# A change to a kernel

A Trainium2 kernel in raw Bass. Each change is traced through the code before it is run; then its result is given, and at the end why.

## The inputs

The reference program's inputs, by name, type and shape:

~~~text
x: float32 [4, 512, 128]
ctx_1024: float32 [4, 154, 128]
mask_1x1xSxS2_if1: int32 [1, 1, 512, 154]
L0_attn_Win: float32 [128, 256]
L0_attn_bin_: float32 [256]
L0_attn_Bp: float32 [256, 16]
L0_attn_Cp: float32 [16, 256]
L0_attn_Dp: float32 [256]
L0_attn_Wout: float32 [256, 128]
L0_attn_bout: float32 [128]
L0_xattn_Wq: float32 [128, 128]
L0_xattn_bq: float32 [128]
L0_xattn_Wk: float32 [128, 128]
L0_xattn_bk: float32 [128]
L0_xattn_Wv: float32 [128, 128]
L0_xattn_bv: float32 [128]
L0_xattn_Wo: float32 [128, 128]
L0_xattn_bo: float32 [128]
L0_ffn_router_w: float32 [8, 128]
L0_ffn_router_b: float32 [8]
L0_ffn_temperature: float32 [1]
L0_ffn_wg: float32 [8, 128, 256]
L0_ffn_wp: float32 [8, 128, 256]
L0_ffn_wo: float32 [8, 256, 128]
~~~

## The kernel

This version passes the check below. Parts that the changes do not touch are left out, as marked.

~~~python
from contextlib import ExitStack
import concourse.bass as bass
from concourse import mybir
P = 128
F32 = mybir.dt.float32
F32R = mybir.dt.float32r
BF16 = mybir.dt.bfloat16
I32 = mybir.dt.int32
ALU = mybir.AluOpType
ACT = mybir.ActivationFunctionType
AX = mybir.AxisListType
LN_EPS = 1e-5
# ... lines 13 to 16 left out
SINKHORN_ITERS = 3
MASKED = -float(2 ** 100)
def build_decoder(nc, x, ctx_seq, mask, Win, bin_, Bp, Cp, Dp, Wout, bout, Wq, bq, Wk, bk, Wv, bv,
                  Wo, bo, router_w, router_b, temperature, wg, wp, wo, out):
    NB, S, D = x.shape
    KEYS = ctx_seq.shape[1]
    INNER, STATE = Bp.shape
    E, _, FF = wg.shape
    H = 16
    DK = D // H
    T = S // P
    HI = INNER // P
    HF = FF // P
    K0 = P
    K1 = KEYS - K0
    Q = 32
    G = H // 4
    KPAD = K0 + Q
    PARTS = 3
    STACK = PARTS * PARTS * DK
    MROW = STACK
    DEEP = MROW + PARTS
    VC = Q
    QSCALE = float(DK) ** -0.5
    NBUF = 8
    LNS = ("mix", "att", "ffn")
    GB = 2
    GROUPS = NB // GB
    assert D == P and S == T * P and K1 <= Q and H * DK == D
    with ExitStack() as ctx:
        def sb(name, shape, dt=F32):
            return ctx.enter_context(nc.sbuf_tensor(name, shape, dt))
        def sem(name):
            return ctx.enter_context(nc.semaphore(name))
        def bank(name):
            return ctx.enter_context(nc.psum_tensor(name, [P, 512], F32))
        ident = sb("ident", [P, P])
        decay = sb("decay", [P, S])
# ... lines 55 to 77 left out
        wgp = [sb("wgp_hi", [P, 2, E, FF], F32R), sb("wgp_lo", [P, 2, E, FF], F32R)]
# ... lines 79 to 84 left out
        ctx_in = sb("ctx_in", [P, NB, 2, D])
# ... lines 86 to 88 left out
        xn = sb("xn", [P, T, D])
        xn_post = sb("xn_post", [P, T, D])
        act_in = [sb("act_hi", [P, S], F32R), sb("act_lo", [P, S], F32R)]
# ... lines 92 to 98 left out
        k_stack = [sb("k_stack%d" % i, [DEEP, H, KPAD], BF16) for i in range(2)]
        sig = sb("sig", [P, HI, S])
        xi_f = sb("xi_f", [P, HI, S])
        xi = [sb("xi_hi", [P, HI, S], F32R), sb("xi_lo", [P, HI, S], F32R)]
        mixT = sb("mixT", [P, S])
        x1 = sb("x1", [P, T, D])
        q_f = sb("q_f", [P, S])
        q_parts = sb("q_parts", [P, PARTS, S], BF16)
        nmax_mask = sb("nmax_mask", [P, T * KEYS])
        nmax = nmax_mask[:, 0:T * H].rearrange("p (t h) -> p t h", t=T)
        m_r = sb("m_r", [P, T, H])
        m_parts = sb("m_parts", [P, T, PARTS, H], BF16)
        mT = sb("mT", [PARTS * H, S], BF16)
# ... lines 112 to 119 stand in the diff
        x2 = sb("x2", [P, T, D])
        logit = sb("logit", [P, GROUPS, T, GB, E])
        route = {n: sb("route_" + n, [P, GROUPS, T, GB, E]) for n in
                 ("diff", "exp", "log", "gate", "norm", "over", "tie", "rank", "pick", "w")}
        rcol = {n: sb("rcol_" + n, [P, GROUPS, T, GB]) for n in ("max", "sum", "lse", "inv", "left", "kept", "kinv", "top")}
        top8 = sb("top8", [P, GROUPS, T, GB, 8])
        ecol = {n: sb("ecol_" + n, [GB * E, 1]) for n in ("nmax", "sum", "lse", "shift")}
# ... lines 127 to 133 stand in the diff
            setup_f[:, INNER + i * HI * D:INNER + (i + 1) * HI * D].rearrange("p (h d) -> p h d", h=HI)
            for i in range(3))
# ... lines 136 to 159 stand in the diff
             "mix_weights", "key_rows_of_ones", "segments_ready"))
        s_x = [sem("x_in_ready%d" % b) for b in range(NB)]
        (s_ctx, s_ctxT, s_chi, s_clo, s_vps, s_ksplit, s_v, s_kscr, s_kst) = (
            sem(n) for n in ("ctx_in_ready", "ctx_transposed", "ctx_hi", "ctx_lo",
                             "kv_product", "k_split", "v_ready", "k_parts_in_dram", "k_stack_ready"))
        s_stat, s_mv, s_veps, s_rstd, s_xn, s_tT, s_hi, s_lo = (
            {k: sem(k + "_" + n) for k in LNS}
# ... lines 167 to 169 left out
        s_cnT, s_cnhi, s_cnlo = (sem(n) for n in ("attn_transposed", "attn_hi_ready", "attn_lo_ready"))
        (s_win, s_eneg, s_eplus, s_lnp, s_sig, s_xi, s_xihi, s_xilo, s_mix, s_scan, s_mixT, s_mixtr, s_x1, s_x1b) = (
            sem(n) for n in ("win_product", "exp_neg_ready", "one_plus_exp", "log_ready", "sigmoid_ready", "xi_ready", "xi_hi", "xi_lo",
                             "mix_product", "scan_done", "mix_ready", "mix_transposed", "x1_ready", "x1_bias"))
        (s_qps, s_qsplit, s_qscr, s_qst, s_sa, s_red, s_msplit, s_mTp, s_mTc, s_mrow, s_sb, s_exp, s_pv,
         s_ctxc, s_ctxtr, s_rz, s_cn, s_yo, s_x2) = (
            sem(n) for n in ("q_product", "q_split", "q_parts_in_dram", "q_stack_ready", "scores_for_max",
                             "max_taken", "max_split", "max_transposed", "max_copied", "max_rows_ready",
                             "scores", "probs", "group_values", "group_copied", "group_transposed", "z_inverse", "attn_normed",
                             "out_product", "x2_ready"))
        (s_res, s_rps, s_logit, s_tm, s_tmexp, s_tmln, s_toE, s_em, s_emexp, s_emln, s_toT, s_gexp, s_route) = (
# ... lines 181 to 191 stand in the diff
            return pS[((NSA + NSB) * b + k) % len(pS)]
        def tokens_view(ps):
            return ps[:, 0:T * GB * E].rearrange("p (t b e) -> p t b e", t=T, b=GB)
        def f32(ap):
            return ap.bitcast(F32)
        def three_pass(eng, out_ap, lhs_hi, lhs_lo, rhs_hi, rhs_lo, start=True, stop=True):
            eng.matmul(out_ap, lhs_hi, rhs_hi, start=start, stop=False, skip_group_check=True)
            eng.matmul(out_ap, lhs_hi, rhs_lo, start=False, stop=False, skip_group_check=True)
            return eng.matmul(out_ap, lhs_lo, rhs_hi, start=False, stop=stop, skip_group_check=True)
        SA_UNITS = [(qt, hs) for qt in range(T) for hs in
                    ([0, 1, 2], [3, 4, 5], [6, 7, 8], [9, 10, 11], [12, 13], [14, 15])]
# ... lines 203 to 210 stand in the diff
        EXPERTS_AT = [17, 18, 19, 20, 21, 22, 23, 24]
        LAST_AT = [3, 3, 6, 6]
        QUERIES_AT = [0, 4, 4, 4, 7, 7, 8, 9, 10, 11, 11, 11]
        KV_AT = [15, 15, 17, 25, 26, 26, 26, 27]
        MIX_AT = [0, 0, 5, 9, 9, 9, 13, 13, 13, 13, 14, 14, 15, 15, 16, 15, 15, 16, 16,
# ... lines 216 to 224 stand in the diff
        TM_PER = SINKHORN_ITERS * TM_STEPS + 1
        EM_PER = SINKHORN_ITERS * EM_STEPS
        def mix_in(b):
            return [("norm_stats", b, "mix"), ("norm_scale", b, "mix"), ("norm", b, "mix"), ("norm_T", b, "mix"),
                    ("hi", b, "mix"), ("lo", b, "mix"), ("win", b, 0), ("exp_neg", b, 0), ("exp_neg", b, 1),
                    ("one_plus", b, 0), ("one_plus", b, 1), ("sigmoid", b, 0), ("sigmoid", b, 1), ("xi", b, 0),
                    ("xi", b, 1), ("xi_hi", b, 0), ("xi_lo", b, 0), ("xi_hi", b, 1), ("xi_lo", b, 1)]
# ... lines 232 to 241 left out
        def last_group(b):
            return [("weigh", b, G - 1), ("copy_group", b, G - 1), ("by_token", b, G - 1), ("attn_norm", b, G - 1)]
        def router(grp):
            steps = [("logits", grp, 0)]
            for it in range(SINKHORN_ITERS):
# ... lines 247 to 253 stand in the diff
                    ("hi", b, "ffn"), ("lo", b, "ffn"), ("residual", b, 0)]
        first = mix_in(0)
        WIN = first.index(("win", 0, 0))
        second = mix_in(1)
        WIN1 = WIN + 1
        STEPS = (first[:1] + [("setup_win", 0, 0)] + first[1:2] + [("ones", 0, 0)] + first[2:WIN + 1]
# ... lines 260 to 263 left out
        for b in range(NB):
# ... lines 265 to 273 left out
            def place(steps, at_slots):
                for step, slot in zip(steps, at_slots, strict=True):
                    slots[slot].append(step)
# ... lines 277 to 280 left out
            if b + 1 < NB:
                place(queries(b + 1), QUERIES_AT)
            if b > 0:
                place(post(b - 1), POST_AT)
            if b + 1 < NB:
                place(keys_values(b + 1), KV_AT)
            if b + 2 < NB:
                place(mix_in(b + 2) + mix_out(b + 2), MIX_AT)
# ... lines 289 to 309 stand in the diff
            sp.dma_start(res[:, 0, :, :], x[0].rearrange("(t p) d -> p t d", p=P)).then_inc(s_x[0], 16)
            sp.dma_start(win_raw, Win).then_inc(s_wwin, 16)
            sp.dma_start(bin_sb[:, :], bin_.rearrange("(h p) -> p h", p=P),
                         allow_slow_non_contiguous=True).then_inc(s_wwin, 16)
            sp.dma_start(ctx_in[:, :, 0, :], ctx_seq[:, 0:K0, :].rearrange("b k d -> k b d")).then_inc(s_ctx, 16)
            sp.dma_start(ctx_in[0:K1, :, 1, :], ctx_seq[:, K0:KEYS, :].rearrange("b k d -> k b d")).then_inc(s_ctx, 16)
            for n, w in enumerate((Wq, Wk, Wv, Wo)):
                sp.dma_start(proj_raw[:, n, :], w).then_inc(s_wproj, 16)
# ... lines 318 to 321 left out
            sp.dma_start(bp_sb[:, :, :], Bp.rearrange("(h p) n -> p h n", p=P)).then_inc(s_wmix, 16)
            sp.dma_start(dp_sb[:, :], Dp.rearrange("(h p) -> p h", p=P),
                         allow_slow_non_contiguous=True).then_inc(s_wmix, 16)
            sp.dma_start(rw_raw[:, :], router_w).then_inc(s_wmix, 16)
            sp.dma_start(bout_sb[:, :], bout.rearrange("(p o) -> p o", o=1)).then_inc(s_wsmall, 16)
            sp.dma_start(bq_sb[:, :], bq.rearrange("(p o) -> p o", o=1)).then_inc(s_wsmall, 16)
            sp.dma_start(bo_row[:, :], bo.partition_broadcast(P)).then_inc(s_wsmall, 16)
            sp.dma_start(rb_row[:, :], router_b.partition_broadcast(P)).then_inc(s_wsmall, 16)
# ... lines 330 to 335 stand in the diff
                        sp.dma_start(res[:, i, :, :], x[i].rearrange("(t p) d -> p t d", p=P)).then_inc(s_x[i], 16)
# ... lines 337 to 342 stand in the diff
                    for a in range(PARTS):
                        sp.dma_start(k_scr[b][a].rearrange("d h n -> h d n"), k_parts[:, a, :]).then_inc(s_kscr, 16)
                elif step == "k_fetch":
                    if b > 0:
                        sp.wait_ge(s_kst, 16 * PARTS * PARTS * b)
                    sp.wait_ge(s_kscr, 16 * PARTS * (b + 1))
                    if b >= 2:
                        sp.wait_ge(s_sb, NSB * (b - 1))
# ... lines 351 to 354 left out
                elif step == "q_park":
                    sp.wait_ge(s_qsplit, 5 * b + 5)
                    for p_ in range(PARTS):
                        sp.dma_start(q_scr[b][p_].rearrange("d h n -> h d n"), q_parts[:, p_, :]).then_inc(s_qscr, 16)
                elif step == "q_fetch":
                    if b > 0:
                        sp.wait_ge(s_qst, 16 * PARTS * b)
                    sp.wait_ge(s_qscr, 16 * PARTS * (b + 1))
                    if b >= 2:
                        sp.wait_ge(s_sb, NSB * (b - 1))
                    for a in range(PARTS):
# ... lines 366 to 380 stand in the diff
            pool.memset(ident[:, :], 1.0).then_inc(s_ones, 1)
            pool.wait_ge(s_ones, 1)
            pool.affine_select(out=ident[:, :], in_=ident[:, :], compare_op=ALU.is_equal, fill=0.0, base=0,
                               pattern=[[-1, P]], channel_multiplier=1).then_inc(s_ident, 1)
# ... lines 385 to 391 left out
            for step, b, n in STEPS:
                if step == "ones":
# ... lines 394 to 397 left out
                    done = 0
                    for value, places in ((1.0, ones), (0.0, zeros)):
                        for where in places:
                            pool.memset(where, value).then_inc(s_kones, 1)
                            done += 1
                            pool.wait_ge(s_kones, done)
                elif step == "split_experts":
                    pool.wait_ge(s_xsplit, n + 1)
                    w, e = divmod(n * EXPERT_STEP, E)
# ... lines 407 to 412 stand in the diff
                                       ).then_inc(s_veps[n], 1)
                    pool.wait_ge(s_veps[n], b + 1)
                    pool.tensor_tensor(ln[n]["rstd"][:, :], ln[n]["veps"][:, :], neghalf[:, :], ALU.pow
                                       ).then_inc(s_rstd[n], 1)
                    if n != "ffn":
                        pool.tensor_scalar(ln[n]["nmean"][:, :], ln[n]["mv"][:, :, 0], -1.0, None, ALU.mult
# ... lines 419 to 427 left out
                elif step == "x1_bias":
                    pool.wait_ge(s_x1, b + 1)
                    pool.tensor_tensor(res[:, b, :, :], x1[:, :, :], bo_row[:, :].unsqueeze(1).broadcast_to([P, T, D]),
                                       ALU.add).then_inc(s_x1b, 1)
                elif step == "residual":
                    pool.wait_ge(s_xn["ffn"], T * (b + 1))
                    pool.tensor_tensor(res[:, b, :, :], x2[:, :, :], xn_post[:, :, :], ALU.add).then_inc(s_res, 1)
        @block.scalar
        def _(act):
            act.add_instruction(mybir.InstLoadActFuncSet(name=nc.get_next_instruction_name(), act_func_set_id=6,
# ... lines 438 to 449 stand in the diff
                    act.copy(win[0][:, :], win_raw).then_inc(s_winhi, 1)
                    act.mul(nbin[:, :], bin_sb[:, :], -1.0).then_inc(s_const, 1)
                elif step == "setup_proj":
                    act.wait_ge(s_projT, 1)
                    act.copy(proj[0][:, :, :], pG[:, :].rearrange("p (n d) -> p n d", n=4)).then_inc(s_projhi, 1)
                elif step == "setup_mix":
                    act.wait_ge(s_cpT, 1)
                    act.copy(rwT[0][:, :], pC[:, HI * STATE:HI * STATE + E]).then_inc(s_rwhi, 1)
# ... lines 458 to 521 left out
                elif step == "copy_group":
                    act.wait_ge(s_pv, G * b + n + 1)
                    if G * b + n >= 2:
                        act.wait_ge(s_ctxtr, G * b + n - 1)
                    act.copy(ctxg[:, n % 2, :], pC[:, :]).then_inc(s_ctxc, 1)
# ... lines 527 to 534 stand in the diff
                                   ).then_inc(s_tmexp, 1)
                elif step == "expert_ln":
                    act.wait_ge(s_tm, TM_PER * b + TM_STEPS * n + 3 + 1)
                    act.activation(rcol["lse"][:, b, :, :], rcol["sum"][:, b, :, :], ACT.Ln).then_inc(s_tmln, 1)
# ... lines 539 to 544 stand in the diff
                    act.activation(ecol["lse"][:, :], ecol["sum"][:, :], ACT.Ln).then_inc(s_emln, 1)
                elif step == "gate_exp":
# ... lines 547 to 556 stand in the diff
            dve.memset(seg[:, :], 1.0)
            dve.memset(mbias_rem[:, :, :, :], 0.0).then_inc(s_seg, 1)
            dve.wait_ge(s_seg, 1)
            dve.memset(seg[:, :].rearrange("p (t e) -> p t e", e=E)[:, :, 0:1], 0.0)
            def split3(src, parts, done, at, steps=range(4)):
                for n in steps:
                    dve.wait_ge(done, at + n)
                    if n in (0, 2):
                        last = dve.tensor_copy(parts(n // 2), src)
                    elif n == 1:
                        last = dve.tensor_tensor(src, src, parts(0), ALU.subtract)
                    else:
                        last = dve.tensor_tensor(parts(2), src, parts(1), ALU.subtract)
# ... lines 570 to 593 stand in the diff
                def of(name):
                    return route[name][:, grp, :, :, :]
                def flat(name):
                    return of(name).rearrange("p t b e -> p (t b e)")
                def col(name):
                    return rcol[name][:, grp, :, :]
                def step(n, ins):
                    ins.then_inc(s_route, 1)
                    dve.wait_ge(s_route, ROUTE_STEPS * grp + n)
                if part == 0:
# ... lines 604 to 608 left out
                    for t in range(T):
                        for i in range(GB):
                            last = dve.max(top8[:, grp, t, i, :], route["norm"][:, grp, t, i, :])
# ... lines 612 to 617 left out
                    dve.tensor_reduce(col("left"), of("over"), AX.X, ALU.add)
# ... lines 619 to 629 left out
            for step, b, n in STEPS:
# ... lines 631 to 774 left out
                elif step == "attn_norm":
                    cols = pG[:, :].rearrange("p (t j v) -> p t j v", t=T, v=VC)
# ... lines 777 to 784 left out
                elif step == "attn_lo":
                    dve.wait_ge(s_cnhi, b + 1)
                    dve.tensor_tensor(act_post[1][:, :], pG[:, :], f32(act_post[0][:, :]), ALU.subtract
                                      ).then_inc(s_cnlo, 1)
                elif step == "x2":
                    dve.wait_ge(s_yo, b + 1)
                    dve.wait_ge(s_x1b, b + 1)
                    if b > 0:
# ... lines 793 to 804 stand in the diff
                                      rb_row[:, :].unsqueeze(1).unsqueeze(1).broadcast_to([P, T, GB, E]), ALU.add
                                      ).then_inc(s_logit, 1)
                    dve.wait_ge(s_logit, b + 1)
                    dve.tensor_scalar(route["norm"][:, b, :, :, :], logit[:, b, :, :, :], rtemp[:, 0:1], None,
                                      ALU.mult).then_inc(s_tm, 1)
                elif step == "expert_max":
                    done = TM_PER * b + TM_STEPS * n + 1
# ... lines 812 to 833 left out
                elif step == "token_log":
                    done = EM_PER * b + EM_STEPS * n
                    dve.wait_ge(s_em, done + 1)
                    dve.wait_ge(s_emln, SINKHORN_ITERS * b + n + 1)
                    dve.tensor_tensor(ecol["shift"][:, :], ecol["nmax"][:, :], ecol["lse"][:, :], ALU.subtract
                                      ).then_inc(s_em, 1)
                    dve.wait_ge(s_em, done + 2)
                    dve.tensor_scalar(elog, pByExpert[b][0:GB * E, :], ecol["shift"][:, 0:1], None, ALU.add
# ... lines 842 to 854 stand in the diff
            def transposes(dst, src):
                for t in range(T):
                    last = pe.transpose(dst[:, t * P:(t + 1) * P], src(t), ident[:, :])
                return last
            def bank_free(b, k):
                before = (NSA + NSB) * b + k - len(pS)
                if before >= 0:
                    row, k = divmod(before, NSA + NSB)
                    if k < NSA:
# ... lines 864 to 892 stand in the diff
                    for n in range(4):
                        last = pe.transpose(pG[:, n * D:(n + 1) * D], proj_raw[:, n, :], ident[:, :])
                    last.then_inc(s_projT, 1)
                elif step == "setup_mix":
                    pe.wait_ge(s_wmix, 16 * 5)
                    for h in range(HI):
# ... lines 899 to 901 left out
                elif step == "setup_mask":
# ... lines 903 to 906 left out
                    for t in range(T):
                        last = pe.transpose(pG_bf[:, t * P:(t + 1) * P], mbias[:, t, 0:K0], ident_bf[:, :])
                    last.then_inc(s_maskT, 1)
                    for t in range(T):
                        last = pe.transpose(pC_bf[:, t * P:(t + 1) * P],
# ... lines 912 to 954 left out
                elif step == "win":
# ... lines 956 to 962 left out
                    for h in range(HI):
                        cols = slice(h * P, (h + 1) * P)
                        three_pass(pe, pAB[h][:, :], win[0][:, cols], win[1][:, cols], act_in[0][:, :],
                                   act_in[1][:, :]).then_inc(s_win, 1)
                elif step == "mix_product":
                    pe.wait_ge(s_mixw, 1)
                    w, dst = ((wscan, pA), (wskip, pB))[n]
                    for h in range(HI):
                        pe.wait_ge(s_xihi, HI * b + HI)
                        pe.wait_ge(s_xilo, HI * b + h + 1)
                        last = three_pass(pe, dst[:, :], w[0][:, h, :], w[1][:, h, :], xi[0][:, h, :],
# ... lines 974 to 986 left out
                elif step == "scores_max":
# ... lines 988 to 993 left out
                    dst = score_bank(b, n)
                    for i, h in enumerate(hs):
                        pe.matmul(dst[:, i * KEYS:(i + 1) * KEYS], q_stack[b % 2][0:STACK, h, qt * P:(qt + 1) * P],
                                  k_stack[b % 2][0:STACK, h, 0:KEYS], start=(i == 0), stop=False,
                                  skip_group_check=True)
# ... lines 999 to 1001 left out
                elif step == "max_T":
                    pe.wait_ge(s_msplit, 4 * b + 4)
                    pe.wait_ge(s_clo, min(b + 2, NB))
                    for t in range(T):
                        last = pe.transpose(pT_bf[0:PARTS * H, t * P:(t + 1) * P],
                                            m_parts[:, t, :, :].rearrange("p a h -> p (a h)"), ident_bf[:, :])
                    last.then_inc(s_mTp, 1)
                elif step == "scores":
                    g, j = SB_UNITS[n]
                    if n == 0:
                        pe.wait_ge(s_mrow, 16 * PARTS * (b + 1))
                    bank_free(b, NSA + n)
                    dst = score_bank(b, NSA + n)
# ... lines 1015 to 1024 stand in the diff
                              ).then_inc(s_sb, 1)
                elif step == "weigh":
                    pe.wait_ge(s_exp, NSB * b + 5 * n + 5)
                    pe.wait_ge(s_v, b + 1)
                    if n > 0:
                        pe.wait_ge(s_ctxc, G * b + n)
                    elif b > 0:
                        pe.wait_ge(s_x2, b)
# ... lines 1033 to 1035 left out
                    for j in range(4):
                        last = pe.matmul(pC[Q * j:Q * (j + 1), :], v_main[:, b % 2, 4 * n + j, :],
                                         prob[:, (u0 + 1 + j) % NBUF, :], start=False, stop=True,
                                         skip_group_check=True)
# ... lines 1040 to 1052 left out
                elif step == "out_product":
# ... lines 1054 to 1056 left out
                    for t in range(T):
                        toks = slice(t * P, (t + 1) * P)
                        last = three_pass(pe, pC[:, toks], act_post[0][:, toks], act_post[1][:, toks],
                                          proj[0][:, 3, :], proj[1][:, 3, :], start=(t == 0))
                    last.then_inc(s_yo, 1)
                elif step == "logits":
# ... lines 1063 to 1068 left out
                    for t in range(T):
                        for i in range(GB):
                            toks = [half[:, GB * b + i, t * P:(t + 1) * P] for half in x3]
                            c0 = (t * GB + i) * E
                            last = three_pass(pe, pLogit[b][:, c0:c0 + E], toks[0], toks[1], rwT[0][:, :],
                                              rwT[1][:, :], start=(c0 == 0))
                    last.then_inc(s_rps, 1)
                elif step == "to_experts":
                    pe.wait_ge(s_tm, TM_PER * b + TM_STEPS * (n + 1) + 1)
                    for t in range(T):
                        last = pe.transpose(pByExpert[b][0:GB * E, t * P:(t + 1) * P],
                                            route["log"][:, b, t, :, :].rearrange("p b e -> p (b e)"), ident[:, :])
                    last.then_inc(s_toE, 1)
                elif step == "to_tokens":
                    pe.wait_ge(s_em, EM_PER * b + EM_STEPS * (n + 1))
                    for t in range(T):
# ... lines 1085 to 1109 stand in the diff
        "L0_ffn_wg", "L0_ffn_wp", "L0_ffn_wo"]
_OUTS = [((4, 512, 128), "float32")]
def kernel(**inputs):
# ... lines 1113 to 1118 left out
    for name in _INS:
        a = _np.ascontiguousarray(inputs[name])
        arrays[f"in_{name}_dram"] = a
        args.append(nc.dram_tensor(f"in_{name}_dram", a.shape, _mybir.dt.from_np(a.dtype), kind="ExternalInput").ap())
    for i, (shape, dtype) in enumerate(_OUTS):
        dt = _mybir.dt.from_np(_np.dtype(dtype))
        args.append(nc.dram_tensor(f"out_{i}_dram", shape, dt, kind="ExternalOutput").ap())
# ... lines 1126 to 1129 left out
~~~

## The check

Each version is built for the chip and then run in the instruction-level simulator with its race detector on. The run must end, and the outputs must be finite and agree with the reference within bounds. A version can fail by a data race, a semaphore race, a deadlock, NaN or inf, wrong values, a read of memory that it has not written, or a refusal by the build. The simulator fills memory that was never written with NaN and refuses most reads of bytes that still belong to an earlier tile.

## Change 1, to the kernel above

~~~diff
--- before.py
+++ after.py
@@ -112,8 +112,7 @@
         prob = sb("prob", [P, NBUF, S])
         wgp_raw = prob[:, 0:2 * E * FF // S, :].rearrange("p u n -> p (u n)").rearrange(
             "p (w e f) -> p w e f", w=2, e=E)
-        wo_sb = prob[:, 0:E * FF // S, :].rearrange("p u n -> p (u n)").rearrange(
-            "p (e h d) -> p e h d", e=E, h=HF)
+        wo_raw = ctx_in[:, :, :, :].rearrange("p b i d -> p (b i d)").rearrange("p (n m) -> p n m", n=2)
         ctxg = sb("ctxg", [P, 2, S])
         rz = sb("rz", [P, G, T, 4])
         cn = sb("cn", [P, T, D])
@@ -127,7 +126,7 @@
         w_gate = sb("w_gate", [P, T, NB, E])
         res = sb("res", [P, NB, T, D])
         x3 = [sb("x3_hi", [P, NB, S], F32R), sb("x3_lo", [P, NB, S], F32R)]
-        q_stack = [sb("q_stack%d" % i, [DEEP, H, S], BF16) for i in range(2)]
+        q_stack = [sb("q_stack%d" % i, [P, H, S], BF16) for i in range(2)]
         setup_f = ctxg[:, :, :].rearrange("p h n -> p (h n)")
         win_raw = setup_f[:, 0:INNER]
         wout_raw, wscan_f, wskip_f = (
@@ -136,24 +135,35 @@
         proj_raw = x2
         mask_sb = nmax_mask[:, 0:T * KEYS].bitcast(I32).rearrange("p (t k) -> p t k", t=T)
         elog, eexp = mixT[0:GB * E, :], q_f[0:GB * E, :]
-        relu = xi_f
-        hid = sig
+        N = E * HF
+        UNITS = NB * N
+        NHID = 3
+        gated = sig
+        hid = xi_f
+        hid_hi, hid_lo = ([xi[p][:, 0, :], xi[p][:, 1, :], act_in[p][:, :]] for p in range(2))
+        woP = [q_stack[0][:, p * E:(p + 1) * E, :].rearrange("p a n -> p (a n)").bitcast(F32R) for p in range(2)]
+        w_rows = q_f[0:GB * E, :]
+        w_wide = [x1[:, :, :].rearrange("p t d -> p (t d)"), decay[:, :], xn[:, :, :].rearrange("p t d -> p (t d)"),
+                  q_parts[:, 0:2, :].rearrange("p a n -> p (a n)").bitcast(F32)] + [prob[:, i, :] for i in range(4)]
+        out_T = cn
         pT, pA, pB, pS0, pS1, pS2, pC, pG = (bank(n) for n in ("pT", "pA", "pB", "pS0", "pS1", "pS2", "pC", "pG"))
         pAB = [pA, pB]
         pS = [pS0, pS1, pS2]
         KCOL, VCOL, RCOL = slice(0, KEYS), slice(2 * P, 3 * P), slice(3 * P, 4 * P)
         pLogit, pByExpert, pByToken = [pB, pC], [pA, pT], [pB, pG]
-        pGate, pUp, pO = [pA, pB], [pS0, pS1], pS2
+        pGate, pUp, pO = [pA, pB], [pS0, pS1], [pS2, pC]
+        pGateT = [pA, pT]
         pG_bf = pG[:, :].bitcast(BF16)
         pC_bf = pC[:, :].bitcast(BF16)
         pT_bf = pT[:, :].bitcast(BF16)
         k_scr = [nc.dram_tensor("k_scr%d" % b, [PARTS, DK, H, KPAD], BF16, kind="Internal").ap() for b in range(NB)]
+        w_scr = nc.dram_tensor("w_scr", [NB * E, S], F32, kind="Internal").ap()
         q_scr = [nc.dram_tensor("q_scr%d" % b, [PARTS, DK, H, S], BF16, kind="Internal").ap() for b in range(NB)]
         s_ones = sem("ones_ready")
-        (s_wwin, s_wmix, s_wsmall, s_wproj, s_wgp, s_wo, s_wo2, s_mask, s_zero, s_ident, s_identb, s_const,
+        (s_wwin, s_wmix, s_wsmall, s_wproj, s_wgp, s_mask, s_zero, s_ident, s_identb, s_const,
          s_bc, s_wsplit, s_xsplit, s_maskb, s_maskT, s_maskTc,
          s_nh, s_cpT, s_rwhi, s_projT, s_projhi, s_proj, s_winhi, s_winsplit, s_mixw, s_kones, s_seg) = (sem(n) for n in (
-             "w_win_in", "w_mix_in", "w_small_in", "w_proj_in", "w_gp_in", "w_o_in", "w_o_rest_in", "mask_in", "zeroed", "ident_ready",
+             "w_win_in", "w_mix_in", "w_small_in", "w_proj_in", "w_gp_in", "mask_in", "zeroed", "ident_ready",
              "ident_bf_ready", "const_ready", "bc_step",
              "w_split", "expert_split", "mask_bias", "mask_transposed", "mask_copied", "neghalf_ready",
              "small_transposed", "rw_hi", "proj_transposed", "proj_hi", "proj_split", "win_hi", "win_split",
@@ -181,11 +191,13 @@
             sem(n) for n in ("residual_ready", "router_product", "logits_ready", "expert_norm_step",
                              "expert_norm_exp", "expert_norm_log", "to_expert_rows", "token_norm_step",
                              "token_norm_exp", "token_norm_log", "to_token_rows", "gate_exp", "route_step"))
-        (s_gp, s_relu, s_up, s_hid, s_down, s_acc, s_out) = (
-            sem(n) for n in ("gate_product", "relu_ready", "up_product", "hidden_ready",
-                             "down_product", "acc_step", "stored"))
-        def at(b):
-            return bass.ds(b, 1)
+        (s_gp, s_gated, s_up, s_hid, s_hidhi, s_hidlo, s_down, s_outc, s_outT, s_add, s_out) = (
+            sem(n) for n in ("gate_product", "gated_ready", "up_product", "hidden_ready", "hidden_hi", "hidden_lo",
+                             "down_product", "out_copied", "out_transposed", "out_added", "stored"))
+        (s_wohi, s_wolo, s_gateT, s_wrow, s_wscr) = (
+            sem(n) for n in ("wo_hi", "wo_lo", "gates_transposed", "gate_rows", "gate_rows_in_dram"))
+        s_wo = [sem("w_o_in%d" % i) for i in range(2)]
+        s_wide = [sem("gate_row_everywhere%d" % i) for i in range(E)]
         def q_bank(b):
             return pA if b > 0 else pS2
         def score_bank(b, k):
@@ -203,8 +215,10 @@
         NSA = len(SA_UNITS)
         SB_UNITS = [(g, j) for g in range(G) for j in (None, 0, 1, 2, 3)]
         NSB = len(SB_UNITS)
-        AHEAD = 2
-        WO_FIRST = (NSB * (NB - 1) + NSB - 5) % NBUF * S // (HF * D)
+        LAG = 2
+        WO_STEP = 2
+        WO_STEPS = E // WO_STEP
+        WO_COLS = WO_STEP * HF * D
         N_SMALL = 5
         EXPERT_STEP = 2
         EXPERT_STEPS = 2 * E // EXPERT_STEP
@@ -216,9 +230,11 @@
                   19, 22, 24, 26, 27, 27, 28, 28]
         POST_AT = [12, 12, 14, 25, 26, 26, 26, 29, 33, 33, 33, 30]
         GROUP_AT = [6, 6, 9, 9]
-        LEFT_STEPS = [1, 1, 3, 2, 3, 3, 3] + SINKHORN_ITERS * [2, 2, 2, 2, 2] + [1, 1, 1, 1]
+        WO_AT = ([0, 0, 6, 9], [5, 8, 11, 14])
+        OUT_T_AFTER = 2
+        LEFT_STEPS = [1, 1, 3, 2, 3, 3, 3] + SINKHORN_ITERS * [2, 2, 2, 2, 2] + [1, 1, 1, 1, 1]
         ROUTER_AT = ([34, 35, 36, 37, 38, 39, 40, 41, 42, 44, 45],
-                     [0, 0, 1, 1, 2, 5, 5, 5, 7, 10, 10, 10, 11, 11, 12, 15, 15, 15, 17, 20, 20, 30, 32, 34])
+                     [0, 0, 1, 1, 2, 5, 5, 5, 7, 10, 10, 10, 11, 11, 12, 15, 15, 15, 17, 20, 20, 29, 30, 32, 34])
         TM_STEPS = 4
         EM_STEPS = 3
         ROUTE_STEPS = 12
@@ -247,7 +263,8 @@
                 steps += [(name, grp, it) for name in
                           ("expert_max", "expert_exp", "expert_sum", "expert_ln", "expert_log", "to_experts",
                            "token_max", "token_exp", "token_log", "to_tokens")]
-            return steps + [("gate_exp", grp, 0), ("gates", grp, 0), ("gates", grp, 1), ("gates", grp, 2)]
+            return steps + [("gate_exp", grp, 0), ("gates", grp, 0), ("gates", grp, 1), ("gates", grp, 2),
+                            ("gates_T", grp, 0)]
         def post(b):
             return [("attn_T", b, 0), ("attn_hi", b, 0), ("attn_lo", b, 0), ("out_product", b, 0), ("x2", b, 0),
                     ("norm_stats", b, "ffn"), ("norm_scale", b, "ffn"), ("norm", b, "ffn"), ("norm_T", b, "ffn"),
@@ -289,21 +306,28 @@
             if b == NB - 2:
                 place(router(0)[:len(ROUTER_AT[0])], ROUTER_AT[0])
             elif b == NB - 1:
+                place([("load_wo", 0, i) for i in range(WO_STEPS)], WO_AT[0])
+                place([("split_wo", 0, i) for i in range(WO_STEPS)], WO_AT[1])
                 place(router(0)[len(ROUTER_AT[0]):], ROUTER_AT[1])
             for g in range(G - 1):
                 place([("weigh", b, g), ("copy_group", b, g), ("by_token", b, g), ("attn_norm", b, g)],
                       [B0 + 5 * g + n for n in GROUP_AT])
             STEPS += [step for slot in slots for step in slot]
-        units = [(b, i) for b in range(GB) for i in range(E * HF)]
         rest = iter(last_group(NB - 1)[1:] + post(NB - 1) + router(1))
         left = [[next(rest) for _ in range(n)] for n in LEFT_STEPS]
-        STEPS += last_group(NB - 1)[:1] + [("expert_up", *units[0])]
-        for k, unit in enumerate(units):
-            if k + 1 < len(units):
-                STEPS.append(("expert_up", *units[k + 1]))
-            STEPS.append(("expert_down", *unit))
+        STEPS += last_group(NB - 1)[:1]
+        for u in range(UNITS + LAG):
+            if u < UNITS:
+                STEPS.append(("expert_up", *divmod(u, N)))
+            if u >= LAG:
+                STEPS.append(("expert_down", *divmod(u - LAG, N)))
+                if (u - LAG) % N == N - 1:
+                    STEPS.append(("out_copy", (u - LAG) // N, 0))
+            if u >= LAG + OUT_T_AFTER and (u - LAG - OUT_T_AFTER) % N == N - 1:
+                STEPS.append(("out_T", (u - LAG - OUT_T_AFTER) // N, 0))
             STEPS += left.pop(0) if left else []
-        STEPS += [step for steps in left for step in steps]
+        STEPS += [("out_T", NB - 1, 0)]
+        assert not left and next(rest, None) is None
         block = ctx.enter_context(nc.Block())
         @block.sync
         def _(sp):
@@ -330,6 +354,9 @@
             sp.dma_start(temp_sb[:, :], temperature.partition_broadcast(P)).then_inc(s_wsmall, 16)
             sp.dma_start(mask_sb, mask.rearrange("a c (t p) k -> p (a c t) k", p=P)).then_inc(s_mask, 16)
             sp.dma_start(res[:, 1, :, :], x[1].rearrange("(t p) d -> p t d", p=P)).then_inc(s_x[1], 16)
+            def fetch_gate(b, e):
+                sp.dma_start(w_wide[e], w_scr[E * b + e:E * b + e + 1, :].rearrange("o n -> (o n)").partition_broadcast(P)
+                             ).then_inc(s_wide[e], 16)
             for step, b, n in STEPS:
                 if step == "load_experts":
                     for i in range(2, NB):
@@ -337,6 +364,28 @@
                     sp.wait_ge(s_qst, 16 * PARTS)
                     sp.dma_start(wgp_raw[:, 0, :, :], wg.rearrange("e d f -> d e f")).then_inc(s_wgp, 16)
                     sp.dma_start(wgp_raw[:, 1, :, :], wp.rearrange("e d f -> d e f")).then_inc(s_wgp, 16)
+                elif step == "load_wo":
+                    if n == 0:
+                        sp.wait_ge(s_ctxT, NB)
+                    if n >= 2:
+                        sp.wait_ge(s_wolo, n - 1)
+                    sp.dma_start(wo_raw[:, n % 2, :].rearrange("p (e h d) -> p e h d", e=WO_STEP, h=HF),
+                                 wo[n * WO_STEP:(n + 1) * WO_STEP].rearrange("e (h p) d -> p e h d", p=P)
+                                 ).then_inc(s_wo[n % 2], 16)
+                elif step == "gates_T":
+                    sp.wait_ge(s_wrow, b + 1)
+                    sp.dma_start(w_scr[GB * E * b:GB * E * (b + 1), :], w_rows).then_inc(s_wscr, 16)
+                    if b == 0:
+                        sp.wait_ge(s_wscr, 16)
+                        sp.wait_ge(s_x1b, NB)
+                        sp.wait_ge(s_xn["att"], T * NB)
+                        sp.wait_ge(s_scan, NB)
+                        sp.wait_ge(s_tT["att"], NB)
+                        sp.wait_ge(s_qscr, 16 * PARTS * NB)
+                        for e in range(E):
+                            if e == 4:
+                                sp.wait_ge(s_pv, G * NB)
+                            fetch_gate(0, e)
                 elif step == "k_park":
                     sp.wait_ge(s_ksplit, 5 * b + 5)
                     sp.wait_ge(s_kones, 10)
@@ -366,15 +415,14 @@
                         rows = slice(a * PARTS * DK, (a + 1) * PARTS * DK)
                         sp.dma_start(q_stack[b % 2][rows, :, :], q_scr[b].rearrange("p d h n -> (p d) h n")
                                      ).then_inc(s_qst, 16)
-            sp.wait_ge(s_pv, G * NB - 1)
-            sp.dma_start(wo_sb[:, 0:WO_FIRST, :, :], wo[0:WO_FIRST].rearrange("e (h p) d -> p e h d", p=P)
-                         ).then_inc(s_wo, 16)
-            sp.wait_ge(s_pv, G * NB)
-            sp.dma_start(wo_sb[:, WO_FIRST:E, :, :], wo[WO_FIRST:E].rearrange("e (h p) d -> p e h d", p=P)
-                         ).then_inc(s_wo2, 16)
-            for b in range(NB):
-                sp.wait_ge(s_acc, AHEAD + T * E * (b + 1))
-                sp.dma_start(out[b].rearrange("(t p) d -> p t d", p=P), res[:, b, :, :]).then_inc(s_out, 16)
+                elif step == "out_T":
+                    sp.wait_ge(s_add, b + 1)
+                    sp.dma_start(out[b].rearrange("(t p) d -> p t d", p=P), res[:, b, :, :]).then_inc(s_out, 16)
+                elif step == "expert_down" and n % HF == HF - 1 and b + 1 < NB:
+                    e = n // HF
+                    sp.wait_ge(s_wscr, 16 * ((b + 1) // GB + 1))
+                    sp.wait_ge(s_gated, N * b + n + 1)
+                    fetch_gate(b + 1, e)
             sp.wait_ge(s_out, 16 * NB)
         @block.gpsimd
         def _(pool):
@@ -407,6 +455,16 @@
                     es = slice(e, e + EXPERT_STEP)
                     pool.tensor_tensor(wgp[1][:, w, es, :], wgp_raw[:, w, es, :], f32(wgp[0][:, w, es, :]),
                                        ALU.subtract).then_inc(s_wsplit, 1)
+                elif step == "split_wo":
+                    pool.wait_ge(s_wohi, n + 1)
+                    cols = slice(n * WO_COLS, (n + 1) * WO_COLS)
+                    pool.tensor_tensor(woP[1][:, cols], wo_raw[:, n % 2, :], f32(woP[0][:, cols]), ALU.subtract
+                                       ).then_inc(s_wolo, 1)
+                elif step == "expert_up":
+                    u = N * b + n
+                    pool.wait_ge(s_hidhi, u + 1)
+                    pool.tensor_tensor(hid_lo[u % NHID], hid[:, u % 2, :], f32(hid_hi[u % NHID]), ALU.subtract
+                                       ).then_inc(s_hidlo, 1)
                 elif step == "norm_scale":
                     pool.wait_ge(s_mv[n], T * (b + 1))
                     pool.tensor_scalar(ln[n]["veps"][:, :], ln[n]["mv"][:, :, 1], LN_EPS, None, ALU.add
@@ -438,12 +496,6 @@
                                                          ins=[], outs=[]))
             act.wait_ge(s_ident, 1)
             act.copy(ident_bf[:, :], ident[:, :]).then_inc(s_identb, 1)
-            act.sem_inc(s_relu, AHEAD)
-            def relu_of(b, i):
-                N = E * HF
-                act.wait_ge(s_gp, N * b + i + 1)
-                act.wait_ge(s_hid, AHEAD + N * b + i - 1)
-                act.activation(relu[:, i % 2, :], pGate[i % 2][:, :], ACT.Relu).then_inc(s_relu, 1)
             for step, b, n in STEPS:
                 if step == "setup_win":
                     act.wait_ge(s_wwin, 32)
@@ -527,8 +579,29 @@
                 elif step == "attn_hi":
                     act.wait_ge(s_cnT, b + 1)
                     act.copy(act_post[0][:, :], pG[:, :]).then_inc(s_cnhi, 1)
+                elif step == "split_wo":
+                    act.wait_ge(s_sb, NSB * (NB - 1))
+                    act.wait_ge(s_wo[n % 2], 16 * (n // 2 + 1))
+                    act.copy(woP[0][:, n * WO_COLS:(n + 1) * WO_COLS], wo_raw[:, n % 2, :]).then_inc(s_wohi, 1)
+                elif step == "gates_T":
+                    act.wait_ge(s_gateT, b + 1)
+                    act.copy(w_rows, pGateT[b][0:GB * E, :]).then_inc(s_wrow, 1)
                 elif step == "expert_up":
-                    relu_of(b, n)
+                    u = N * b + n
+                    act.wait_ge(s_hid, u + 1)
+                    if u >= NHID:
+                        act.wait_ge(s_down, u - NHID + 1)
+                    else:
+                        act.wait_ge(s_mix, 2 * NB)
+                        act.wait_ge(s_qps, NB)
+                    act.copy(hid_hi[u % NHID], hid[:, u % 2, :]).then_inc(s_hidhi, 1)
+                elif step == "out_copy":
+                    act.wait_ge(s_down, N * (b + 1))
+                    if b > 0:
+                        act.wait_ge(s_outT, b)
+                    else:
+                        act.wait_ge(s_cnT, NB)
+                    act.copy(out_T[:, :, :].rearrange("p t d -> p (t d)"), pO[b % 2][:, :]).then_inc(s_outc, 1)
                 elif step == "expert_exp":
                     act.wait_ge(s_tm, TM_PER * b + TM_STEPS * n + 2 + 1)
                     act.activation(route["exp"][:, b, :, :, :], route["diff"][:, b, :, :, :], ACT.Exp
@@ -539,6 +612,8 @@
                 elif step == "token_exp":
                     done = SINKHORN_ITERS * b + n
                     act.wait_ge(s_em, EM_PER * b + EM_STEPS * n + 1)
+                    if b > 0:
+                        act.wait_ge(s_wscr, 16 * b)
                     act.activation(eexp, pByExpert[b][0:GB * E, :], ACT.Exp, bias=ecol["nmax"][:, :],
                                    accum_out=ecol["sum"][:, :]).then_inc(s_emexp, 1)
                     act.wait_ge(s_emexp, done + 1)
@@ -547,10 +622,6 @@
                     act.wait_ge(s_toT, SINKHORN_ITERS * (b + 1))
                     act.activation(route["gate"][:, b, :, :, :], tokens_view(pByToken[b]), ACT.Exp
                                    ).then_inc(s_gexp, 1)
-            N = E * HF
-            with act.Fori(GB, NB) as b:
-                for i in range(N):
-                    relu_of(b, i)
         @block.vector
         def _(dve):
             dve.memset(decay[:, :], DECAY)
@@ -570,24 +641,6 @@
                     last.then_inc(done, 1)
             def normed(b, kind):
                 return {"mix": res[:, b, :, :], "att": x1[:, :, :], "ffn": x2[:, :, :]}[kind]
-            dve.sem_inc(s_hid, AHEAD)
-            dve.sem_inc(s_acc, AHEAD)
-            def hidden(b, i):
-                done = E * HF * b + i
-                dve.wait_ge(s_relu, AHEAD + done + 1)
-                dve.wait_ge(s_up, done + 1)
-                dve.wait_ge(s_down, AHEAD + done - 1)
-                dve.tensor_tensor(hid[:, i % 2, :], relu[:, i % 2, :], pUp[i % 2][:, :], ALU.mult).then_inc(s_hid, 1)
-            def gated_sum(b, e):
-                if isinstance(b, int) and e == 0:
-                    dve.wait_ge(s_res, b + 1)
-                dve.wait_ge(s_down, AHEAD + E * HF * b + HF * (e + 1))
-                if e > 0:
-                    dve.wait_ge(s_acc, AHEAD + T * (E * b + e))
-                for t in range(T):
-                    row = res[:, at(b), t, :].rearrange("p o d -> p (o d)")
-                    dve.scalar_tensor_tensor(out=row, in0=pO[:, t * D:(t + 1) * D], scalar=w_gate[:, t, at(b), e],
-                                             in1=row, op0=ALU.mult, op1=ALU.add).then_inc(s_acc, 1)
             def wide(col):
                 return col.unsqueeze(3).broadcast_to([P, T, GB, E])
             def gates(grp, part):
@@ -793,12 +846,25 @@
                         dve.wait_ge(s_res, b)
                     dve.tensor_tensor(x2[:, :, :], res[:, b, :, :], pC[:, :].rearrange("p (t d) -> p t d", t=T),
                                       ALU.add).then_inc(s_x2, 1)
-                elif step == "expert_down":
-                    hidden(b, n)
-                    if n >= HF and n % HF == 0:
-                        gated_sum(b, n // HF - 1)
-                    elif n == E * HF - 1:
-                        gated_sum(b, E - 1)
+                elif step == "expert_up":
+                    u = N * b + n
+                    dve.wait_ge(s_gp, u + 1)
+                    dve.wait_ge(s_wide[n // HF], 16 * (b + 1))
+                    if u == 0:
+                        dve.wait_ge(s_xilo, HI * NB)
+                    dve.scalar_tensor_tensor(out=gated[:, u % 2, :], in0=pGate[u % 2][:, :], scalar=0.0,
+                                             in1=w_wide[n // HF], op0=ALU.max, op1=ALU.mult).then_inc(s_gated, 1)
+                    dve.wait_ge(s_gated, u + 1)
+                    dve.wait_ge(s_up, u + 1)
+                    if u >= 2:
+                        dve.wait_ge(s_hidlo, u - 1)
+                    dve.tensor_tensor(hid[:, u % 2, :], gated[:, u % 2, :], pUp[u % 2][:, :], ALU.mult
+                                      ).then_inc(s_hid, 1)
+                elif step == "out_T":
+                    dve.wait_ge(s_outT, b + 1)
+                    dve.wait_ge(s_res, b + 1)
+                    dve.tensor_tensor(res[:, b, :, :], res[:, b, :, :],
+                                      pO[b % 2][:, :].rearrange("p (t d) -> p t d", t=T), ALU.add).then_inc(s_add, 1)
                 elif step == "logits":
                     dve.wait_ge(s_rps, b + 1)
                     dve.tensor_tensor(logit[:, b, :, :, :], tokens_view(pLogit[b]),
@@ -842,13 +908,6 @@
                                       ).then_inc(s_em, 1)
                 elif step == "gates":
                     gates(b, n)
-            dve.wait_ge(s_res, NB)
-            with dve.Fori(GB, NB) as b:
-                for i in range(E * HF):
-                    hidden(b, i)
-                    if i >= HF and i % HF == 0:
-                        gated_sum(b, i // HF - 1)
-                gated_sum(b, E - 1)
         @block.tensor
         def _(pe):
             pe.wait_ge(s_ident, 1)
@@ -864,29 +923,34 @@
                         pe.wait_ge(s_red, NSA * row + k + 1)
                     else:
                         pe.wait_ge(s_exp, NSB * row + k - NSA + 1)
-            pe.sem_inc(s_down, AHEAD)
-            def up(b, i):
-                N = E * HF
-                e, hf = divmod(i, HF)
+            def up(b, n):
+                u = N * b + n
+                e, hf = divmod(n, HF)
                 cols = slice(hf * P, (hf + 1) * P)
-                x3_b = [half[:, at(b), :].rearrange("p o n -> p (o n)") for half in x3]
-                pe.wait_ge(s_relu, AHEAD + N * b + i - 1)
-                three_pass(pe, pGate[i % 2][:, :], wgp[0][:, 0, e, cols], wgp[1][:, 0, e, cols], x3_b[0], x3_b[1]
+                x3_b = [half[:, b, :] for half in x3]
+                if u >= 2:
+                    pe.wait_ge(s_gated, u - 1)
+                three_pass(pe, pGate[u % 2][:, :], wgp[0][:, 0, e, cols], wgp[1][:, 0, e, cols], x3_b[0], x3_b[1]
                            ).then_inc(s_gp, 1)
-                pe.wait_ge(s_hid, AHEAD + N * b + i - 1)
-                three_pass(pe, pUp[i % 2][:, :], wgp[0][:, 1, e, cols], wgp[1][:, 1, e, cols], x3_b[0], x3_b[1]
+                if u >= 2:
+                    pe.wait_ge(s_hid, u - 1)
+                three_pass(pe, pUp[u % 2][:, :], wgp[0][:, 1, e, cols], wgp[1][:, 1, e, cols], x3_b[0], x3_b[1]
                            ).then_inc(s_up, 1)
-            def down(b, i):
-                N = E * HF
-                e, hf = divmod(i, HF)
-                pe.wait_ge(s_hid, AHEAD + N * b + i + 1)
-                if hf == 0:
-                    pe.wait_ge(s_acc, AHEAD + T * (E * b + e))
-                for t in range(T):
-                    toks = slice(t * P, (t + 1) * P)
-                    last = pe.matmul(pO[:, toks], hid[:, i % 2, toks], wo_sb[:, e, hf, :],
-                                     start=(hf == 0 and t == 0), stop=(hf == HF - 1), skip_group_check=True)
-                last.then_inc(s_down, 1)
+            def down(b, n):
+                u = N * b + n
+                w_hi, w_lo = (half[:, n * D:(n + 1) * D] for half in woP)
+                ps = pO[b % 2][:, :]
+                pe.wait_ge(s_hidhi, u + 1)
+                if n == 0 and b >= 2:
+                    pe.wait_ge(s_add, b - 1)
+                elif n == 0 and b == 1:
+                    pe.wait_ge(s_x2, NB)
+                    pe.wait_ge(s_logit, GROUPS)
+                pe.matmul(ps, w_hi, hid_hi[u % NHID], start=(n == 0), stop=False, skip_group_check=True)
+                pe.matmul(ps, w_lo, hid_hi[u % NHID], start=False, stop=False, skip_group_check=True)
+                pe.wait_ge(s_hidlo, u + 1)
+                pe.matmul(ps, w_hi, hid_lo[u % NHID], start=False, stop=(n == N - 1), skip_group_check=True
+                          ).then_inc(s_down, 1)
             for step, b, n in STEPS:
                 if step == "setup_proj":
                     pe.wait_ge(s_wproj, 16 * 6)
@@ -1015,10 +1079,10 @@
                     if j is None:
                         for c in range(4):
                             pe.matmul(dst[Q * c:Q * (c + 1), :], k_stack[b % 2][:, 4 * g + c, K0:KPAD],
-                                      q_stack[b % 2][:, 4 * g + c, :], start=True, stop=False, skip_group_check=True)
+                                      q_stack[b % 2][0:DEEP, 4 * g + c, :], start=True, stop=False, skip_group_check=True)
                         bias = mbiasT_rem
                     else:
-                        pe.matmul(dst[:, :], k_stack[b % 2][:, 4 * g + j, 0:K0], q_stack[b % 2][:, 4 * g + j, :],
+                        pe.matmul(dst[:, :], k_stack[b % 2][:, 4 * g + j, 0:K0], q_stack[b % 2][0:DEEP, 4 * g + j, :],
                                   start=True, stop=False, skip_group_check=True)
                         bias = mbiasT
                     pe.matmul(dst[:, :], ident_bf[:, :], bias[:, :], start=False, stop=True, skip_group_check=True
@@ -1085,25 +1149,27 @@
                         last = pe.transpose(pByToken[b][:, t * GB * E:(t + 1) * GB * E], elog[:, t * P:(t + 1) * P],
                                             ident[0:GB * E, 0:GB * E])
                     last.then_inc(s_toT, 1)
+                elif step == "gates_T":
+                    pe.wait_ge(s_route, ROUTE_STEPS * (b + 1))
+                    for t in range(T):
+                        last = pe.transpose(pGateT[b][0:GB * E, t * P:(t + 1) * P],
+                                            w_gate[:, t, b * GB:(b + 1) * GB, :].rearrange("p b e -> p (b e)"),
+                                            ident[:, :])
+                    last.then_inc(s_gateT, 1)
                 elif step == "expert_up":
                     if (b, n) == (0, 0):
                         pe.wait_ge(s_wsplit, EXPERT_STEPS)
                         pe.wait_ge(s_exp, NSB * NB)
+                        pe.wait_ge(s_wrow, 1)
                         pe.wait_ge(s_toT, SINKHORN_ITERS)
                     up(b, n)
                 elif step == "expert_down":
                     if (b, n) == (0, 0):
-                        pe.wait_ge(s_wo, 16)
-                        pe.wait_ge(s_wo2, 16)
+                        pe.wait_ge(s_wolo, WO_STEPS)
                     down(b, n)
-            pe.wait_ge(s_route, ROUTE_STEPS * GROUPS)
-            N = E * HF
-            with pe.Fori(GB, NB) as b:
-                up(b, 0)
-                for i in range(N):
-                    if i + 1 < N:
-                        up(b, i + 1)
-                    down(b, i)
+                elif step == "out_T":
+                    pe.wait_ge(s_outc, b + 1)
+                    transposes(pO[b % 2], lambda t: out_T[:, t, :]).then_inc(s_outT, 1)
 _INS = ["x", "ctx_1024", "mask_1x1xSxS2_if1", "L0_attn_Win", "L0_attn_bin_", "L0_attn_Bp", "L0_attn_Cp", "L0_attn_Dp",
         "L0_attn_Wout", "L0_attn_bout", "L0_xattn_Wq", "L0_xattn_bq", "L0_xattn_Wk", "L0_xattn_bk", "L0_xattn_Wv",
         "L0_xattn_bv", "L0_xattn_Wo", "L0_xattn_bo", "L0_ffn_router_w", "L0_ffn_router_b", "L0_ffn_temperature",
~~~

### Trace

1. Hunks, in order:
 - `wo_sb` becomes `wo_raw`, a view of `ctx_in`. `q_stack` goes from DEEP to P partitions.
 - New views: `hid_hi/hid_lo` on `xi` and `act_in`; `woP` on `q_stack[0]`; `w_rows` on `q_f`; `w_wide` on `x1`, `decay`, `xn`, `q_parts`, `prob`; `out_T` on `cn`. `pO` = [pS2, pC], `pGateT` = [pA, pT]. New DRAM `w_scr`.
 - Semaphores `s_relu`, `s_acc`, `s_wo2` and the AHEAD presets go; `s_gated`, `s_hidhi`, `s_hidlo`, `s_wscr`, `s_wide[e]`, `s_add` and others come.
 - Schedule: LAG = 2, `WO_AT`, `LEFT_STEPS`, `ROUTER_AT`, a new `gates_T`; all 64 units unrolled.
 - sync: `load_wo`, `gates_T`, `out_T` and `expert_down` branches. gpsimd: `split_wo` and the low half of hid.
 - scalar: `split_wo`, `gates_T`, hi copy, `out_copy`. vector: gated product and final add. tensor: new up/down, `gates_T`, `out_T`. The Fori loops go.

2. Sizes. `_OUTS` gives NB = 4, S = 512, D = 128. `WO_AT` has 4 entries per row, so E//2 = 4 and E = 8. `wo_raw` halves hold NB\*2\*D/2 = 512 words, and `WO_COLS` = 2\*HF\*128 must equal that for the copy, so HF = 2 and N = 16, UNITS = 64. `woP[p]` is 8\*512 bf16 = 2048 fp32 = 16\*128: it fits. `q_stack` keeps its bytes per partition, so SBUF does not grow.

3. Counts in the schedule. router(grp) is 1 + 30 + 1 + 3 + 1 = 36 steps; `ROUTER_AT` has 11 + 25 entries, so `strict=True` holds. `rest` is 3 + 12 + 36 = 51; `LEFT_STEPS` sums to 16 + 30 + 5 = 51 over 27 entries. The assert passes.

4. `wo` staging. Does `woP` overwrite a live q_stack? `act.wait_ge(s_sb, NSB * (NB - 1))` puts the write after all scores of b = 0..2, the last user of `q_stack[0]` being b = 2. `load_wo` waits `s_ctxT >= NB` before reusing `ctx_in`, and for n >= 2 waits `s_wolo >= n - 1`, the Pool read of the same half. Each half has its own semaphore `s_wo[n % 2]`, with at most one DMA outstanding. Closed.

5. Hidden units. u = 0: DVE waits `s_gp`, `s_wide[0] >= 16`, `s_xilo`, then writes `gated`, waits on `s_gated`, then writes `hid[:,0]`. ACT copies hi after `s_hid >= 1`, Pool takes lo after `s_hidhi >= 1`. u = 3 reuses slot 0 behind `s_down >= 1`, the last matmul that reads `hid_lo[0]`. `hid[:,0]` is rewritten at u = 2 behind `s_hidlo >= 1`. Closed by those waits.

6. Banks. Is pA free at expert_up(0,0)? `pGateT[0]` is read by ACT before `s_wrow` = 1, which PE waits for. pS0/pS1/pS2 are covered by `s_exp >= NSB * NB`. pC for b = 1 waits `s_x2 >= NB` and `s_logit >= GROUPS`; logits(1) is the 16th item of `rest`, thus issued at u = 6, while down(1,0) comes at u = 18. This ordering is sound.

7. First gate rows. gates_T(0) on sync stores `w_rows` (`s_wscr` to 16), then waits for the x1, xn, decay and q_parts users, and for `s_pv >= 16` before the prob slices. weigh(3,3) follows on PE and needs nothing later from sync. The s_scan increments are in left-out lines; the printed wait names NB of them.

8. Next gate rows. sync runs in STEPS order: at `expert_down` with n odd and b + 1 < NB it does `sp.wait_ge(s_wscr, 16 * ((b + 1) // GB + 1))`.
 - b = 0: (1)//2 + 1 = 1, so 16 is needed, already posted by gates_T(0).
 - b = 1: (2)//2 + 1 = 2, so 32 is needed.
 - b = 2: (3)//2 + 1 = 2, again 32.
 Who raises `s_wscr` to 32? Only gates_T(1), through `sp.dma_start(w_scr[GB * E * b:...], w_rows).then_inc(s_wscr, 16)`, and this is in the sync program too.

9. Question: does gates_T(1) precede the first b = 1 fetch in STEPS? In the unit loop, trip u emits up(u), down(u - 2), any out_T, and then `left.pop(0)`. `left[k]` is therefore emitted at u = k. gates_T(1) is the last item of `rest`, alone in the last `left` entry, index 26, so it is emitted at u = 26. The first b = 1 fetch is expert_down(1,1): u - LAG = 17, so u = 19. That is seven trips earlier; expert_down (1,3), (1,5), (1,7) at u = 21, 23, 25 also stand in front.

10. Consequence. At u = 19 sync waits for `s_wscr >= 32` with the value at 16. The increment that would satisfy it is issued by sync itself, later in the same stream. The Trainium skill's page on DMA says a semaphore wait happens on the issuing sequencer before dispatch, so nothing behind it can be issued. No other engine increments `s_wscr`.

11. Spread of the stop. The fetches for b = 1 were issued during downs (0,1)..(0,15), so PE, ACT and DVE continue through u = 31. At u = 32 DVE waits `s_wide[0] >= 48`, which never comes; PE and ACT stall behind it. Stores in `out_T` never start, since out_T(0) also follows expert_down(1,1) on sync. Token_exp of group 1 needs only `s_wscr >= 16`, so the router does finish, but its rows stay in `q_f`.

12. Remaining places. `out_copy` into `cn` waits `s_cnT >= NB` for b = 0 and `s_outT >= b` later; `pO[b % 2]` reuse waits `s_add >= b - 1`. These are sound on the printed lines, and no race was found before u = 19.

13. Weighing. The self-wait on `s_wscr` is certain on every schedule, as it depends only on program order on one queue and fixed counts. Nothing found earlier competes. The forecast is a hang.

Verdict before the run: it deadlocks (chance of passing: 3 in 100).

### Result

The version deadlocked.

~~~text
DeadlockException: Deadlock detected!
simulate(): machine quiescent with 30 timeline(s) still parked — deadlock:
  core 0 I-1271: parked on SemWait { wait: SyncWait { sync_type: semaphore, id: 221, ant_name: Some("hidden_ready"), wait_mode: sem_ge_imm, wait_value: Some(33), wait_reg: None }, receive_overhead_ns: 4 }
  core 0 I-231: parked on SemWait { wait: SyncWait { sync_type: semaphore, id: 233, ant_name: Some("gate_rows_in_dram"), wait_mode: sem_ge_imm, wait_value: Some(32), wait_reg: None }, receive_overhead_ns: 0 }
  core 0 I-2547: parked on SemWait { wait: SyncWait { sync_type: semaphore, id: 236, ant_name: Some("gate_row_everywhere0"), wait_mode: sem_ge_imm, wait_value: Some(48), wait_reg: None }, receive_overhead_ns: 7 }
  core 0 I-4760: parked on SemWait { wait: SyncWait { sync_type: semaphore, id: 219, ant_name: Some("gated_ready"), wait_mode: sem_ge_imm, wait_value: Some(33), wait_reg: None }, receive_overhead_ns: 29 }
[cut]
~~~

## Trying a fix

Steps 8 to 10 found it: I-231, parked on `gate_rows_in_dram` at 32, is sync in `expert_down` (1,1), ahead of its own `gates_T` store. `gated_ready` 33 and `gate_row_everywhere0` 48 are the stalled consumers at unit 32. Refills without stored rows must be deferred behind that store.

~~~diff
--- before.py
+++ after.py
@@ -358,4 +358,9 @@
                 sp.dma_start(w_wide[e], w_scr[E * b + e:E * b + e + 1, :].rearrange("o n -> (o n)").partition_broadcast(P)
                              ).then_inc(s_wide[e], 16)
+            def refill(b, e):
+                sp.wait_ge(s_wscr, 16 * ((b + 1) // GB + 1))
+                sp.wait_ge(s_gated, N * b + HF * (e + 1))
+                fetch_gate(b + 1, e)
+            parked, stored = [], 0
             for step, b, n in STEPS:
                 if step == "load_experts":
@@ -387,4 +392,8 @@
                                 sp.wait_ge(s_pv, G * NB)
                             fetch_gate(0, e)
+                    stored = b + 1
+                    for late, e in parked:
+                        refill(late, e)
+                    parked = []
                 elif step == "k_park":
                     sp.wait_ge(s_ksplit, 5 * b + 5)
@@ -421,7 +430,8 @@
                 elif step == "expert_down" and n % HF == HF - 1 and b + 1 < NB:
                     e = n // HF
-                    sp.wait_ge(s_wscr, 16 * ((b + 1) // GB + 1))
-                    sp.wait_ge(s_gated, N * b + n + 1)
-                    fetch_gate(b + 1, e)
+                    if (b + 1) // GB < stored:
+                        refill(b, e)
+                    else:
+                        parked.append((b, e))
             sp.wait_ge(s_out, 16 * NB)
         @block.gpsimd
~~~

Rows 0 to 3 of b = 2 are now fetched right after the second store, at trip 26. They need `s_gated` at most 24, which DVE reaches without them, and the first is used at unit 32. Each fetch keeps both its waits, so the row overwrite and the DRAM read stay ordered. No space is added. The risk is a race or wrong values in units 32 to 63 or in the output path, which the stop hid; the printed waits there look closed. Chance of passing: 83 in 100.

The patched version passed the check.

The passing run confirms that the stop is gone and shows no second fault; the patched version was not run on a chip. The patch cures the fault and gives up no part of the change. The refills of rows 0 to 3 for b = 2 only move behind the store of the rows that they read. The parked wait for `gated_ready` 33 stands in unit 34 on PE, not in unit 32: `pe.wait_ge(s_gated, u - 1)`. It is unit 32 that would make the increment. Another place is `LEFT_STEPS`, if `gates_T` could be brought before trip 19.

## Why change 1 failed

The rule is that an engine must not wait for an increment that only its own later instruction makes. It follows from the code's order and from the Trainium skill's overview page, which gives each engine one instruction stream.

Before the change there was no `w_scr`: `gated_sum` read `w_gate` from SBUF, and PE waited for `s_route` before its Fori loop, so sync had no gate rows to store and fetch.

A chip would hang as well; not run.

The trace in hindsight. The forecast of a hang was right. Steps 8 to 10 decided it, and they hold: the threshold, the two trips and the single engine that both waits and increments.

Step 11 foretold the wait on `s_wide[0]`, and the message prints its value.

Step 7 leaned on left-out lines for the `s_scan` increments. The deadlock alone does not settle the orderings closed in steps 4 to 7 and 12. The patched version ran through them to the end, and the race detector reported nothing.

To carry over. When an engine's program follows a schedule list and one branch waits for an increment that only the same engine's instruction or DMA in another branch makes, compute the list positions of both for every loop index at which the threshold steps up.
